# A change to a kernel

A Trainium2 kernel in Tile. Each change is traced through the code before it is run; then its result is given, and at the end why.

## The inputs

From the reference program:

~~~python
kernel_name = 'mk_recurrent_d1_jaxref_r4_78e0d2'
~~~

The reference program's inputs, by name, type and shape:

~~~text
L0_attn_x: float32 [8, 512, 512]
L0_attn_Wq: float32 [512, 512]
L0_attn_Wk: float32 [512, 512]
L0_attn_Wv: float32 [512, 512]
L0_attn_Wo: float32 [512, 512]
L0_attn_Wg1: float32 [512, 32]
L0_attn_Wg2: float32 [32, 512]
L0_attn_norm_weight: float32 [512]
L0_ffn_gate_w: float32 [16, 512]
L0_ffn_Wg: float32 [16, 512, 128]
L0_ffn_Wu: float32 [16, 512, 128]
L0_ffn_Wd: float32 [16, 128, 512]
L0_ffn_sWg: float32 [512, 128]
L0_ffn_sWu: float32 [512, 128]
L0_ffn_sWd: float32 [128, 512]
L0_ffn_shared_gate_w: float32 [512, 1]
~~~

## The kernel

This version passes the check below.

~~~python
from contextlib import ExitStack, contextmanager, nullcontext
import numpy as np
import concourse.bass as bass
import concourse.tile as tile
from concourse import mybir
from concourse._compat import with_exitstack
from concourse.ap import dram_disjoint_views
F32 = mybir.dt.float32
F16 = mybir.dt.float16
I32 = mybir.dt.int32
U32 = mybir.dt.uint32
AF = mybir.ActivationFunctionType
ALU = mybir.AluOpType
AX = mybir.AxisListType
P = 128
B, N, D = 8, 512, 512
H, HD = 16, 32
G, HG = 4, 4
C = 128
NC = N // C
NT = B * NC
KC = D // P
E, F, TOPK = 16, 128, 4
EA = E + 1
RK = HD
Q = 32
LN_EPS, RMS_EPS = 1e-5, 1e-6
BASE = 10000.0
NB = (B * N * TOPK + E * (P - 1)) // P
WE = KC * 2 * F + D
TMP = 4
FIRST = 2
NBQ = -(-NB // 4)
BURST = 16
SWAP = [(i + HD // 2) % HD for i in range(HD)]
def shape_constants():
    f = np.float32
    c = {}
    lam = -(f(2.0) ** (f(-8.0) * (np.arange(H, dtype=f) + f(1.0)) / f(H))).astype(f)
    i = np.arange(C, dtype=f)
    diff = i[None, :] - i[:, None]
    dec = np.exp(lam[None, :, None] * np.maximum(diff, f(0.0))[:, None, :])
    c["dmask"] = np.where(diff[:, None, :] >= 0, dec, f(0.0))
    dq = np.exp(lam[:, None] * (i[None, :] + f(1.0)))
    c["dq"] = np.repeat(dq.reshape(G, HG, 1, C), HD, axis=2).reshape(G, P, C).transpose(1, 0, 2)
    c["dk"] = np.exp(lam[None, :] * (f(C) - f(1.0) - i[:, None]))
    lc = np.exp(lam * f(C))
    c["lamc"] = np.repeat(lc.reshape(G, HG, 1), HD, axis=2).reshape(G, P).T
    half = HD // 2
    theta = (f(BASE) ** (f(-2.0) * np.arange(half, dtype=f) / f(HD))).astype(f)
    ang = (np.arange(N, dtype=f)[None, :] * theta[:, None]).astype(f)
    c["cos"] = np.tile(np.cos(ang), (2 * HG, 1))
    c["sin"] = np.tile(np.concatenate([-np.sin(ang), np.sin(ang)], axis=0), (HG, 1))
    c["ident"] = np.eye(P)
    sel = np.zeros((P, H - HG + Q))
    exp = np.zeros((H, G, P))
    for g in range(G):
        for j in range(HG):
            sel[j * HD : (j + 1) * HD, H - HG + j] = 1.0 / HD
            exp[g * HG + j, g, j * HD : (j + 1) * HD] = 1.0
    c["sel"] = sel
    c["four"] = np.tile(np.eye(Q), (P // Q, P // Q))
    c["fold"] = np.tile(np.eye(Q)[:, :EA], (P // Q, 1))
    c["tri"] = np.triu(np.ones((P, P)), 1)
    c["iota_e"] = np.tile(np.arange(E), (P, 1))
    c["reset"] = np.tile((np.arange(NT) > 0)[None], (P, E)).reshape(P, E * NT)
    out = {k: np.ascontiguousarray(v.reshape(P, -1), dtype=f) for k, v in c.items()}
    out["exp"] = exp.reshape(H, D).astype(f)
    out["iota_b"] = (np.arange(P, dtype=f)[:, None] // Q * NBQ + np.arange(NBQ, dtype=f)).astype(f)
    out["count"] = np.tile(np.repeat(np.arange(NB), BURST), (P, 1)).astype(np.float16)
    out["token"] = (
        np.arange(NT)[None, :] * P + np.arange(P)[:, None] - B * N // 2).astype(np.float16)
    return out
@with_exitstack
def tile_block(ctx: ExitStack, tc: tile.TileContext, a: dict, out: bass.AP):
    nc = tc.nc
    PSUM = bass.MemoryType.PSUM
    x = a["x"]
    dram = ctx.enter_context(tc.tile_pool(name="dram", bufs=1, space=bass.MemoryType.DRAM))
    const = ctx.enter_context(tc.tile_pool(name="const", bufs=1))
    pp = ctx.enter_context(tc.tile_pool(name="pp", bufs=1, space=PSUM))
    def bank(tag, name):
        return pp.tile([P, 512], F32, tag=tag, name=name, bufs={"a": 4, "k": 1, "m": 1, "d": 2}[tag])
    xn_d = dram.tile([B * N, D + E], F32, name="xn_d", tag="xn_d")
    xT_d = [dram.tile([P, KC * N], F32, name=f"xT_d{b}", tag=f"xT_d{b}") for b in range(B)]
    sh_d = [dram.tile([N, D], F32, name=f"sh_d{b}", tag=f"sh_d{b}") for b in range(B)]
    s_d = [dram.tile([N, D], F32, name=f"s_d{b}", tag=f"s_d{b}") for b in range(FIRST)]
    y_d = dram.tile([NB * P, D], F32, name="y_d", tag="y_d")
    def load(pool, name, shape, dt=F32):
        t = pool.tile(shape, dt, tag=name, name=name, bufs=1)
        flat = t if len(shape) == 2 else t.rearrange(
            "p a b -> p (a b)" if len(shape) == 3 else "p a b c -> p (a b c)")
        nc.sync.dma_start(flat, a[name])
        return t
    def load_w(pool, name):
        t = pool.tile([P, KC, D], F32, tag=name, name=name, bufs=1)
        nc.sync.dma_start(t, a[name].rearrange("(k p) n -> p k n", p=P))
        return t
    eps_ln = const.tile([P, 1], F32, tag="eps_ln", name="eps_ln")
    nc.vector.memset(eps_ln, LN_EPS)
    eps_rms = const.tile([P, 1], F32, tag="eps_rms", name="eps_rms")
    nc.vector.memset(eps_rms, RMS_EPS)
    left = ExitStack()
    right = ExitStack()
    ctx.enter_context(left)
    ctx.enter_context(right)
    att = ctx.enter_context(tc.tile_pool(name="att", bufs=1, side="left"))
    scr1 = left.enter_context(tc.tile_pool(name="scr1", bufs=1, side="left"))
    p1 = right.enter_context(tc.tile_pool(name="p1", bufs=1, side="right"))
    xs_of = {}
    def load_x(b):
        t = p1.tile([P, NC, D], F32, tag="x", name=f"x_{b}", bufs=3)
        nc.sync.dma_start(t, x[b].rearrange("(t p) d -> p t d", p=P))
        xs_of[b] = t
    load_x(0)
    ident = load(const, "ident", [P, P])
    rt_w = load(p1, "rt_w", [P, KC, Q])
    fold = load(p1, "fold", [P, EA])
    load_x(1)
    sw = p1.tile([P, WE], F32, tag="sw", name="sw", bufs=1)
    nc.sync.dma_start(sw, a["experts"][:, E, :])
    iota_e = load(p1, "iota_e", [P, E])
    tri = load(p1, "tri", [P, P])
    reset = load(p1, "reset", [P, E * NT])
    token = load(const, "token", [P, NT], F16)
    iota_b = load(p1, "iota_b", [P, NBQ])
    ones = p1.tile([P, P], F32, tag="ones", name="ones")
    nc.vector.memset(ones, 1.0)
    load_x(2)
    wv = load_w(const, "wv")
    wg1 = load(const, "wg1", [P, KC, Q])
    wg2 = load(const, "wg2", [P, P])
    four = load(const, "four", [P, P])
    wge = load(const, "wge", [P, D])
    wk = load_w(const, "wk")
    cos = load(const, "cos", [P, N])
    sin = load(const, "sin", [P, N])
    wq = load_w(const, "wq")
    dk = load(const, "dk", [P, H])
    lamc = load(const, "lamc", [P, G])
    dq = load(const, "dq", [P, G, C])
    dmask = load(const, "dmask", [P, H, C])
    sel = load(const, "sel", [P, H - HG + Q])
    nw = load(const, "nw", [P, G])
    wo = load_w(const, "wo")
    for g in range(G):
        nc.vector.tensor_scalar(wo[:, g, :], wo[:, g, :], nw[:, g : g + 1], None, ALU.mult)
    w4 = p1.tile([P, NT, TOPK], F32, tag="w4", name="w4")
    posi = const.tile([P, TOPK, NT], I32, tag="posi", name="posi")
    sp = const.tile([P, 2, TOPK * NT], F16, tag="slot", name="sp")
    eoff = const.tile([P, 2, NBQ], I32, tag="eoff", name="eoff")
    def of_block(what, i):
        return eoff[i // NBQ * Q : i // NBQ * Q + 1, what, i % NBQ : i % NBQ + 1]
    idx = p1.tile([P, TOPK, NT], F32, tag="idx", name="idx")
    last_pe = []
    @contextmanager
    def on_pe():
        with tc.issue_after(last_pe[-1]) if last_pe else nullcontext():
            yield
        traced = nc.cur_bb.bb.instructions
        last_pe.append(next(
            i for i in reversed(traced) if i.engine == mybir.EngineType.PE))
    xT_of, xT1_of, plT_of, lg_of, h1_of, sg_of = ({} for _ in range(6))
    oh = p1.tile([P, TOPK, E, NT], F32, tag="oh", name="oh")
    mask = p1.tile([P, E, NT], F32, tag="mask", name="mask")
    def norm(b):
        xs = xs_of[b]
        mv = p1.tile([P, NC, 2], F32, tag="mv", name=f"mv_{b}", bufs=2)
        for t in range(NC):
            st = p1.tile([P, 6], F32, tag="st", name=f"st_{b}_{t}", bufs=4)
            nc.vector.bn_stats(st, xs[:, t, :])
            nc.vector.bn_aggr(mv[:, t, :], st)
        rstd = p1.tile([P, NC], F32, tag="rstd", name=f"rstd_{b}", bufs=2)
        nc.scalar.activation(rstd, mv[:, :, 1], AF.Sqrt, bias=eps_ln, scale=1.0)
        nc.vector.reciprocal(rstd, rstd)
        for t in range(NC):
            nc.vector.tensor_scalar(
                xs[:, t, :], xs[:, t, :], mv[:, t, 0:1], rstd[:, t : t + 1],
                ALU.subtract, ALU.mult)
        nc.sync.dma_start(
            xn_d[b * N : (b + 1) * N, :D].rearrange("(t p) d -> p t d", p=P), xs)
    def turn(b):
        xs = xs_of.pop(b)
        if b:
            xT = p1.tile([P, KC, N], F32, tag="xT1", name=f"xT1_{b}", bufs=2)
        else:
            xT = xT_of[b] = att.tile([P, KC, N], F32, tag="xT", name=f"xT_{b}", bufs=1)
        xT1_of[b] = xT
        for k in range(KC):
            ps = bank("a", f"psT_{b}_{k}")
            with on_pe():
                for t in range(NC):
                    nc.tensor.transpose(
                        ps[:, t * P : (t + 1) * P], xs[:, t, k * P : (k + 1) * P], ident)
            nc.scalar.copy(xT[:, k, :], ps)
        if b:
            nc.sync.dma_start(xT_d[b], xT.rearrange("p k n -> p (k n)"))
    def route_1(b):
        plT = bank("a", f"plT_{b}")
        with on_pe():
            for k in range(KC):
                nc.tensor.matmul(
                    plT[k * Q : (k + 1) * Q, :], lhsT=rt_w[:, k, :], rhs=xT1_of[b][:, k, :],
                    start=True, stop=True)
        lT = p1.tile([P, N], F32, tag="lT", name=f"lT_{b}", bufs=1)
        nc.vector.tensor_copy(lT, plT)
        plT_of[b] = lT
    def route_2(b):
        lT = plT_of.pop(b)
        pl = bank("a", f"pl_{b}")
        with on_pe():
            for t in range(NC):
                nc.tensor.matmul(
                    pl[:, t * EA : (t + 1) * EA], lhsT=lT[:, t * P : (t + 1) * P], rhs=fold,
                    start=True, stop=True)
        lg = p1.tile([P, NC, EA], F32, tag="lg", name=f"lg_{b}", bufs=2)
        nc.vector.tensor_copy(lg.rearrange("p t e -> p (t e)"), pl[:, : NC * EA])
        sg = p1.tile([P, NC], F32, tag="sg", name=f"sg_{b}", bufs=2)
        nc.scalar.activation(sg, lg[:, :, E], AF.Sigmoid)
        sg_of[b] = sg
        mx = p1.tile([P, NC, 8], F32, tag="mx", name=f"mx_{b}", bufs=2)
        ix = p1.tile([P, NC, 8], U32, tag="ix", name=f"ix_{b}", bufs=2)
        for t in range(NC):
            nc.vector.max(mx[:, t, :], lg[:, t, :E])
            nc.vector.max_index(ix[:, t, :], mx[:, t, :], lg[:, t, :E])
        bt = slice(b * NC, (b + 1) * NC)
        nc.vector.tensor_copy(
            idx[:, :, bt].rearrange("p r t -> p t r"), ix[:, :, :TOPK])
        e4 = p1.tile([P, NC, TOPK], F32, tag="e4", name=f"e4_{b}", bufs=2)
        nc.vector.tensor_tensor(
            e4, mx[:, :, :TOPK], mx[:, :, 0:1].to_broadcast([P, NC, TOPK]), ALU.subtract)
        nc.scalar.activation(e4, e4, AF.Exp)
        den = p1.tile([P, NC], F32, tag="den", name=f"den_{b}", bufs=2)
        nc.vector.tensor_reduce(den, e4, axis=AX.X, op=ALU.add)
        nc.vector.reciprocal(den, den)
        nc.vector.tensor_tensor(
            w4[:, bt, :], e4, den.unsqueeze(2).to_broadcast([P, NC, TOPK]), ALU.mult)
        for q in range(TOPK):
            nc.vector.tensor_tensor(
                oh[:, q, :, bt], idx[:, q, bt].unsqueeze(1).to_broadcast([P, E, NC]),
                iota_e.unsqueeze(2).to_broadcast([P, E, NC]), ALU.is_equal)
        for q in range(1, TOPK):
            nc.vector.tensor_tensor(
                mask[:, :, bt], mask[:, :, bt] if q > 1 else oh[:, 0, :, bt], oh[:, q, :, bt],
                ALU.add)
    def share_1(b):
        pg = bank("m", f"pg_{b}")
        pu = bank("d", f"pu_{b}")
        for ps, o in ((pg, 0), (pu, F)):
            with on_pe():
                for k in range(KC):
                    nc.tensor.matmul(
                        ps, lhsT=sw[:, k * 2 * F + o : k * 2 * F + o + F],
                        rhs=xT1_of[b][:, k, :], start=(k == 0), stop=(k == KC - 1))
        sl = p1.tile([P, N], F32, tag="sl", name=f"sl_{b}", bufs=2)
        nc.scalar.activation(sl, pg, AF.Silu)
        h = p1.tile([P, N], F32, tag="h1", name=f"h1_{b}", bufs=2)
        nc.vector.tensor_tensor(h, sl, pu, ALU.mult)
        h1_of[b] = h
    def share_2(b):
        h, sg = h1_of.pop(b), sg_of.pop(b)
        xT1_of.pop(b)
        sh = p1.tile([P, NC, D], F32, tag="sh1", name=f"sh1_{b}", bufs=2)
        for t in range(NC):
            py = bank("m" if t % 2 else "d", f"pys_{b}_{t}")
            with on_pe():
                nc.tensor.matmul(
                    py, lhsT=h[:, t * P : (t + 1) * P], rhs=sw[:, KC * 2 * F :],
                    start=True, stop=True)
            if t % 2:
                nc.vector.tensor_scalar(sh[:, t, :], py, sg[:, t : t + 1], None, ALU.mult)
            else:
                nc.scalar.activation(sh[:, t, :], py, AF.Copy, scale=sg[:, t : t + 1])
        nc.sync.dma_start(sh_d[b].rearrange("(t p) d -> p t d", p=P), sh)
    def sort():
        wt = p1.tile([P, NT, E], F32, tag="h1", name="wt", bufs=2)
        wr = p1.tile([P, NT, E], F32, tag="sl", name="wr", bufs=2)
        for r in range(TOPK):
            nc.gpsimd.tensor_tensor(
                wr if r else wt, oh[:, r].rearrange("p e t -> p t e"),
                w4[:, :, r : r + 1].to_broadcast([P, NT, E]), ALU.mult)
            if r:
                nc.gpsimd.tensor_tensor(wt, wt, wr, ALU.add)
        nc.sync.dma_start(xn_d[:, D:].rearrange("(t p) e -> p t e", p=P), wt)
        mf = mask.rearrange("p e t -> p (e t)")
        before = bank("a", "before")
        total = bank("a", "total")
        with on_pe():
            nc.tensor.matmul(total, lhsT=ones, rhs=mf, start=True, stop=True)
            nc.tensor.matmul(before, lhsT=tri, rhs=mf, start=True, stop=True)
        incl = p1.tile([P, E, NT], F32, tag="incl", name="incl")
        fl = incl.rearrange("p e t -> p (e t)")
        nc.vector.tensor_tensor_scan(fl, reset, total, 0.0, ALU.mult, ALU.add)
        ci = p1.tile([P, E], I32, tag="ci", name="ci")
        nc.vector.tensor_scalar(ci, incl[:, :, NT - 1], float(P - 1), None, ALU.add)
        nc.vector.tensor_scalar(ci, ci, 7, None, ALU.logical_shift_right)
        nb = p1.tile([P, E], F32, tag="nb", name="nb")
        nc.vector.tensor_copy(nb, ci)
        end = p1.tile([P, E], F32, tag="end", name="end")
        nc.vector.tensor_tensor_scan(end, ones[:, :E], nb, 0.0, ALU.mult, ALU.add)
        nc.vector.tensor_tensor(nb, end, nb, ALU.subtract)
        nc.vector.tensor_scalar(nb, nb, float(P), None, ALU.mult)
        at = p1.tile([P, E, NT], F32, tag="at", name="at")
        af = at.rearrange("p e t -> p (e t)")
        nc.vector.tensor_tensor(af, fl, total, ALU.subtract)
        nc.vector.tensor_tensor(af, af, before, ALU.add)
        nc.vector.tensor_tensor(at, at, nb.unsqueeze(2).to_broadcast([P, E, NT]), ALU.add)
        oa = p1.tile([P, TOPK, E, NT], F32, tag="x", name="oa", bufs=3)
        for r in range(TOPK):
            nc.vector.tensor_tensor(oa[:, r], oh[:, r], at, ALU.mult)
        pos = p1.tile([P, TOPK, NT], F32, tag="pos", name="pos")
        nc.vector.tensor_reduce(
            pos, oa.rearrange("p r e t -> p r t e"), axis=AX.X, op=ALU.add)
        nc.vector.tensor_copy(posi, pos)
        bl = p1.tile([P, 2, TOPK * NT], I32, tag="bl", name="bl")
        flat = posi.rearrange("p r t -> p (r t)")
        nc.vector.tensor_scalar(bl[:, 0], flat, P - 1, None, ALU.bitwise_and)
        nc.vector.tensor_scalar(bl[:, 1], flat, 7, None, ALU.logical_shift_right)
        nc.vector.tensor_copy(sp, bl)
        cm = p1.tile([P, NBQ, E], F32, tag="cm", name="cm")
        nc.vector.tensor_tensor(
            cm, end.unsqueeze(1).to_broadcast([P, NBQ, E]),
            iota_b.unsqueeze(2).to_broadcast([P, NBQ, E]), ALU.is_le)
        ef = p1.tile([P, NBQ], F32, tag="ef", name="ef")
        nc.vector.tensor_reduce(ef, cm, axis=AX.X, op=ALU.add)
        nc.vector.tensor_scalar(eoff[:, 0], ef, float(E - 1), float(WE), ALU.min, ALU.mult)
        nc.vector.tensor_scalar(eoff[:, 1], ef, float(E - 1), float(D), ALU.min, ALU.add)
    def table(room):
        acc = room[:, :NB]
        free = [2 * NB]
        half = room.bitcast(F16)
        def part(width):
            free[0] += width * BURST
            return half[:, free[0] - width * BURST : free[0]].rearrange(
                "p (q j) -> p q j", j=BURST)
        count = part(NB)
        nc.sync.dma_start(count.rearrange("p q j -> p (q j)"), a["count"])
        homes = [(part(P), part(NB)) for _ in range(2)]
        for i in range(0, TOPK * NT, BURST):
            place, block = homes[i // BURST % 2]
            lists = slice(i, i + BURST)
            nc.vector.tensor_tensor(
                place, count[:, :P], sp[:, 0, lists].unsqueeze(1).to_broadcast([P, P, BURST]),
                ALU.is_equal)
            nc.vector.tensor_tensor(
                place, place, token[:, i % NT :][:, :BURST].unsqueeze(1).to_broadcast(
                    [P, P, BURST]), ALU.mult)
            nc.vector.tensor_tensor(
                block, count, sp[:, 1, lists].unsqueeze(1).to_broadcast([P, NB, BURST]),
                ALU.is_equal)
            yield
            pn = bank("d", f"pn_{i}")
            with on_pe():
                for j in range(BURST):
                    nc.tensor.matmul(
                        pn[:, :NB], lhsT=place[:, :, j], rhs=block[:, :, j], start=(j == 0),
                        stop=(j == BURST - 1))
            if i:
                nc.vector.tensor_tensor(acc, acc, pn[:, :NB], ALU.add)
            else:
                nc.vector.tensor_copy(acc, pn[:, :NB])
        t = const.tile([P, NB], I32, tag="slot", name="slot")
        nc.vector.tensor_scalar(t, acc, float(B * N // 2), None, ALU.add)
        slots.append(t)
    other = []
    def home(b):
        return other[0] if other and (b - FIRST) % 2 else att
    def load_xT(b):
        xT = home(b).tile([P, KC, N], F32, tag="xT", name=f"xT_{b}", bufs=1)
        nc.sync.dma_start(xT.rearrange("p k n -> p (k n)"), xT_d[b])
        xT_of[b] = xT
    slots = []
    scr = [scr1]
    v_of, on_of, kT_of, qT_of, qd_of, sc_of, st_of, g1_of, rs_of, kd_of = ({} for _ in range(10))
    def value(b, t):
        if t == 0:
            v_of[b] = att.tile([P, NC, D], F32, tag="v", name=f"v_{b}", bufs=2)
        pv = bank("d" if t % 2 else "m", f"pv_{b}_{t}")
        with on_pe():
            for k in range(KC):
                nc.tensor.matmul(
                    pv, lhsT=xT_of[b][:, k, t * P : (t + 1) * P], rhs=wv[:, k, :],
                    start=(k == 0), stop=(k == KC - 1))
        nc.scalar.copy(v_of[b][:, t, :], pv)
    def gate_1(b):
        pg1 = bank("a", f"pg1_{b}")
        with on_pe():
            for k in range(KC):
                nc.tensor.matmul(
                    pg1[k * Q : (k + 1) * Q, :], lhsT=wg1[:, k, :], rhs=xT_of[b][:, k, :],
                    start=True, stop=True)
        g1_of[b] = att.tile([P, N], F32, tag="tmp", name=f"g1_{b}", bufs=TMP)
        nc.vector.tensor_copy(g1_of[b], pg1)
    def gate_2(b):
        pf = bank("a", f"pf_{b}")
        with on_pe():
            nc.tensor.matmul(pf, lhsT=four, rhs=g1_of[b], start=True, stop=True)
        g1_of[b] = att.tile([P, N], F32, tag="tmp", name=f"g2_{b}", bufs=TMP)
        nc.vector.tensor_copy(g1_of[b], pf)
    def gate_3(b):
        on_of[b] = home(b).tile([P, G, N], F32, tag="on", name=f"on_{b}", bufs=1)
        g1 = g1_of.pop(b)
        p2s = [bank("a", f"p2_{b}_{g}") for g in range(G)]
        with on_pe():
            for g in range(G):
                gq = slice(g * Q, (g + 1) * Q)
                nc.tensor.matmul(
                    p2s[g], lhsT=wg2[gq, :], rhs=g1[gq, :], start=True, stop=True)
        for g in range(G):
            nc.scalar.activation(on_of[b][:, g, :], p2s[g], AF.Sigmoid)
    def rotated(b, g, n, w):
        ps = bank("m" if n == "k" else "d", f"p{n}_{b}_{g}")
        with on_pe():
            for k in range(KC):
                nc.tensor.matmul(
                    ps, lhsT=w[:, k, g * P : (g + 1) * P], rhs=xT_of[b][:, k, :],
                    start=(k == 0), stop=(k == KC - 1))
        s = att.tile([P, N], F32, tag="tmp", name=f"s{n}_{b}_{g}", bufs=TMP)
        nc.scalar.activation(s, ps, AF.Silu)
        w_ = att.tile([P, N], F32, tag="tmp", name=f"sw{n}_{b}_{g}", bufs=TMP)
        nc.vector.stream_shuffle(w_, s, SWAP)
        r = att.tile([P, N], F32, tag=f"{n}T", name=f"{n}T_{b}_{g}", bufs=2)
        nc.vector.tensor_tensor(r, s, cos, ALU.mult)
        nc.vector.tensor_tensor(w_, w_, sin, ALU.mult)
        nc.vector.tensor_tensor(r, r, w_, ALU.add)
        return r
    def key(b, g):
        kT_of[g] = rotated(b, g, "k", wk)
    def query(b, g):
        qT_of[g] = rotated(b, g, "q", wq)
    def by_token(b, g):
        pk = bank("k", f"pk_{b}_{g}")
        with on_pe():
            for c in range(NC - 1):
                nc.tensor.transpose(
                    pk[:, c * P : (c + 1) * P], kT_of[g][:, c * C : (c + 1) * C], ident)
        kd = scr[0].tile([P, NC - 1, HG, HD], F32, tag="kd", name=f"kd_{b}_{g}")
        nc.vector.tensor_tensor(
            kd, pk[:, : (NC - 1) * P].rearrange("p (c h d) -> p c h d", c=NC - 1, d=HD),
            dk[:, g * HG : (g + 1) * HG].unsqueeze(1).unsqueeze(3).to_broadcast(
                [P, NC - 1, HG, HD]), ALU.mult)
        kd_of[g] = pk[:, (NC - 1) * P :], kd
    def scores(b, g):
        pkv, kd = kd_of.pop(g)
        with on_pe():
            for c in range(NC - 1):
                for j in range(HG):
                    h = g * HG + j
                    nc.tensor.matmul(
                        pkv[j * HD : (j + 1) * HD, c * HD : (c + 1) * HD], lhsT=kd[:, c, j, :],
                        rhs=v_of[b][:, c, h * HD : (h + 1) * HD], start=True, stop=True)
        kT, qT = kT_of.pop(g), qT_of.pop(g)
        sc_of[g] = []
        pss = [bank("a", f"ps_{b}_{g}_{j}") for j in range(HG)]
        with on_pe():
            for c in range(NC):
                cs = slice(c * C, (c + 1) * C)
                for j in range(HG):
                    hs = slice(j * HD, (j + 1) * HD)
                    nc.tensor.matmul(
                        pss[j][:, cs], lhsT=kT[hs, cs], rhs=qT[hs, cs], start=True, stop=True)
        st = scr[0].tile([P, NC - 1, HD], F32, tag="state", name=f"state_{b}_{g}")
        nc.vector.tensor_copy(st[:, 0], pkv[:, :HD])
        for c in range(1, NC - 1):
            nc.vector.scalar_tensor_tensor(
                st[:, c], st[:, c - 1], lamc[:, g : g + 1], pkv[:, c * HD : (c + 1) * HD],
                ALU.mult, ALU.add)
        st_of[g] = st
        qd = scr[0].tile([P, NC - 1, C], F32, tag="qd", name=f"qd_{b}_{g}")
        nc.vector.tensor_tensor(
            qd, qT[:, C:].rearrange("p (c t) -> p c t", t=C),
            dq[:, g].unsqueeze(1).to_broadcast([P, NC - 1, C]), ALU.mult)
        qd_of[g] = qd
        for j in range(HG):
            s = scr[0].tile([P, NC, C], F32, tag="sc", name=f"sc_{b}_{g}_{j}", bufs=4)
            nc.vector.tensor_tensor(
                s, pss[j].rearrange("p (c t) -> p c t", t=C),
                dmask[:, g * HG + j].unsqueeze(1).to_broadcast([P, NC, C]), ALU.mult)
            sc_of[g].append(s)
    def output(b, g):
        po = bank("d", f"po_{b}_{g}")
        st, qd, sc = st_of.pop(g), qd_of.pop(g), sc_of.pop(g)
        with on_pe():
            for c in range(1, NC):
                for j in range(HG):
                    hs = slice(j * HD, (j + 1) * HD)
                    nc.tensor.matmul(
                        po[hs, c * C : (c + 1) * C], lhsT=st[hs, c - 1, :], rhs=qd[hs, c - 1, :],
                        start=(c == 1), stop=False)
            for c in range(NC):
                for j in range(HG):
                    h = g * HG + j
                    nc.tensor.matmul(
                        po[j * HD : (j + 1) * HD, c * C : (c + 1) * C],
                        lhsT=v_of[b][:, c, h * HD : (h + 1) * HD],
                        rhs=sc[j][:, c], start=False, stop=(c == NC - 1))
        nc.vector.tensor_tensor(on_of[b][:, g, :], po, on_of[b][:, g, :], ALU.mult)
    def squares(b):
        pr = bank("a", f"pr_{b}")
        for g in range(G):
            sq = scr[0].tile([P, N], F32, tag="sc", name=f"sq_{b}_{g}", bufs=4)
            nc.scalar.activation(sq, on_of[b][:, g, :], AF.Square)
            with on_pe():
                for c in range(NC):
                    nc.tensor.matmul(
                        pr[c * Q : (c + 1) * Q, :C], lhsT=sel[:, H - HG - g * HG :][:, :Q],
                        rhs=sq[:, c * C : (c + 1) * C], start=(g == 0), stop=(g == G - 1))
        rs = att.tile([P, C], F32, tag="tmp", name=f"rs_{b}", bufs=TMP)
        nc.scalar.activation(rs, pr[:, :C], AF.Sqrt, bias=eps_rms, scale=1.0)
        nc.vector.reciprocal(rs, rs)
        rs_of[b] = rs
    def normed(b):
        pbs = [bank("a", f"pb_{b}_{c}") for c in range(NC)]
        rs = rs_of.pop(b)
        with on_pe():
            for g in range(G):
                for c in range(NC):
                    cq = slice(c * Q, c * Q + H)
                    nc.tensor.matmul(
                        pbs[c][:, g * C : (g + 1) * C], lhsT=wge[cq, g * P : (g + 1) * P],
                        rhs=rs[cq, :], start=True, stop=True)
        for c in range(NC):
            oc = on_of[b][:, :, c * C : (c + 1) * C]
            nc.vector.tensor_tensor(
                oc, oc, pbs[c].rearrange("p (g t) -> p g t", t=C), ALU.mult)
    def project(b, t):
        pw = bank("d", f"pw_{b}_{t}")
        with on_pe():
            for g in range(G):
                nc.tensor.matmul(
                    pw, lhsT=on_of[b][:, g, t * P : (t + 1) * P], rhs=wo[:, g, :],
                    start=(g == 0), stop=(g == G - 1))
        return pw
    def enter(b, step=lambda: None):
        key(b, 0)
        step()
        query(b, 0)
        step()
        key(b, 1)
        step()
        by_token(b, 0)
        query(b, 1)
        step()
    def sequence(b, step, projected, before=None, defer=False):
        n = b + 1 if b + 1 < B else None
        ahead = n is not None and n != FIRST
        def project_tiles(q, ts):
            if q is not None:
                for t in ts:
                    projected(q, t, project(q, t))
                if NC - 1 in ts:
                    on_of.pop(q)
        fill = ([0], [1], [2], [3], [], [], [], []) if n is not None else (
            [], [], [], [0], [1], [], [2], [3])
        for g in range(G):
            scores(b, g)
            step()
            if g + 2 < G:
                key(b, g + 2)
            elif n is not None:
                value(n, 2 * (g - 2))
            if g + 1 < G:
                by_token(b, g + 1)
            project_tiles(before, fill[2 * g])
            step()
            if g + 2 < G:
                query(b, g + 2)
                if g + 3 == G and n is not None and n not in xT_of:
                    load_xT(n)
            elif n is not None and defer:
                (gate_1, gate_2)[g - 2](n)
            if g + 2 == G and n is not None:
                value(n, 1)
            project_tiles(before, fill[2 * g + 1])
            output(b, g)
            step()
        if n is not None:
            if defer:
                gate_3(n)
            value(n, 3)
        v_of.pop(b)
        squares(b)
        step()
        if ahead:
            key(n, 0)
            query(n, 0)
        normed(b)
        step()
        if ahead:
            key(n, 1)
            by_token(n, 0)
            query(n, 1)
        if not defer:
            gates = [gate_1, gate_2, gate_3] if n is not None else []
            for half in ([0, 1], [2, 3], []):
                if gates:
                    gates.pop(0)(n)
                project_tiles(b, half)
        step()
    def spill(b, t, pw):
        s = att.tile([P, D], F32, tag="tmp", name=f"so_{b}_{t}", bufs=TMP)
        nc.scalar.copy(s, pw)
        nc.sync.dma_start(s_d[b][t * P : (t + 1) * P, :], s)
    def first():
        for b in range(B):
            if b + 3 < B:
                load_x(b + 3)
            if b + 2 < B:
                norm(b + 2)
            if b + 1 < B:
                turn(b + 1)
                yield
            route_1(b)
            yield
            share_1(b)
            yield
            route_2(b)
            yield
            share_2(b)
            yield
        yield
        sort()
    norm(0)
    norm(1)
    turn(0)
    pieces = first()
    for _ in range(5):
        next(pieces)
    given = 0
    def along():
        nonlocal given
        given += 5
        while given >= 3:
            given -= 3
            next(pieces, None)
    for t in range(NC):
        value(0, t)
        along()
    gate_1(0)
    gate_2(0)
    gate_3(0)
    along()
    enter(0, along)
    sequence(0, along, spill)
    for _ in pieces:
        pass
    right.close()
    exps = right.enter_context(
        tc.tile_pool(name="exps", bufs=1, side="right", reuse_waits="tile"))
    wexp = exps.tile([P, EA - 1, WE], F32, tag="wexp", name="wexp")
    wflat = wexp.rearrange("p e w -> p (e w)")
    LATE = 4
    for e in range(E - LATE):
        nc.sync.dma_start(wexp[:, e, :], a["experts"][:, e, :])
    filling = table(wflat[:, (E - LATE) * WE :])
    for b in range(1, FIRST):
        at_step = iter(range(99))
        sequence(b, lambda: next(filling, None) if next(at_step) > 1 else None, spill)
    for _ in filling:
        pass
    slot = slots[0]
    for e in range(E - LATE, E):
        nc.sync.dma_start(wexp[:, e, :], a["experts"][:, e, :])
    left.close()
    blkp = left.enter_context(
        tc.tile_pool(name="blkp", bufs=1, side="left", reuse_waits="tile"))
    xg_of, xt_of, off_of, h_of, hT_of, done, gone = {}, {}, {}, {}, {}, [], []
    def gather(i):
        xg = blkp.tile([P, D + E], F32, tag="xg", name=f"xg_{i}", bufs=5)
        nc.gpsimd.indirect_dma_start(
            out=xg, out_offset=None, in_=xn_d,
            in_offset=bass.IndirectOffsetOnAxis(ap=slot[:, i : i + 1], axis=0))
        xg_of[i] = xg
    def transpose_x(i):
        with tc.issue_after(done[-1]) if done else nullcontext():
            _, (off_of[i],) = nc.values_load_multi_w_load_instructions(
                of_block(0, i), engines=[mybir.EngineType.PE], min_val=0,
                max_val=(E - 1) * WE, bass_reorder=False,
                skip_runtime_bounds_check_because="sort() takes the minimum with the last place")
        xg = xg_of[i]
        pt = bank("a", f"pt_{i}")
        for k in range(KC):
            nc.tensor.transpose(
                pt[:, k * P : (k + 1) * P], xg[:, k * P : (k + 1) * P], ident)
        xt = att.tile([P, KC, P], F32, tag="qT" if i % 2 else "kT", name=f"xt_{i}", bufs=2)
        nc.scalar.copy(xt.rearrange("p k t -> p (k t)"), pt)
        xt_of[i] = xt
    def gate_up(i):
        off = off_of[i]
        xt = xt_of.pop(i)
        pg = bank("k" if i % 2 else "m", f"pgu_{i}")
        for k in range(KC):
            nc.tensor.matmul(
                pg[:, : 2 * F], lhsT=xt[:, k, :], rhs=wflat[:, bass.ds(off + k * 2 * F, 2 * F)],
                start=(k == 0), stop=(k == KC - 1))
        sl = blkp.tile([P, F], F32, tag="sl", name=f"slb_{i}")
        nc.scalar.activation(sl, pg[:, :F], AF.Silu)
        nc.vector.tensor_tensor(sl, sl, pg[:, F : 2 * F], ALU.mult)
        h_of[i] = sl
    def transpose_h(i):
        ph = bank("a", f"ph_{i}")
        done.append(nc.tensor.transpose(ph[:, :P], h_of.pop(i), ident).ins)
        hT = blkp.tile([F, P], F32, tag="hT", name=f"hT_{i}")
        nc.vector.tensor_copy(hT, ph[:, :P])
        hT_of[i] = hT
    def down(i):
        py = bank("d", f"py_{i}")
        nc.tensor.matmul(
            py, lhsT=hT_of.pop(i), rhs=wflat[:, bass.ds(off_of.pop(i) + KC * 2 * F, D)],
            start=True, stop=True)
        with tc.issue_after(gone[-1]) if gone else nullcontext():
            _, (at,) = nc.values_load_multi_w_load_instructions(
                of_block(1, i), engines=[mybir.EngineType.DVE], min_val=D,
                max_val=D + E - 1, bass_reorder=False,
                skip_runtime_bounds_check_because="sort() takes the minimum with the last place")
        y = att.tile([P, D], F32, tag="tmp", name=f"y_{i}", bufs=TMP)
        gone.append(nc.vector.tensor_scalar(
            y, py, xg_of.pop(i)[:, bass.ds(at, 1)], None, ALU.mult).ins)
        nc.sync.dma_start(y_d[i * P : (i + 1) * P, :], y)
    for i in range(3):
        gather(i)
    for i in range(2):
        transpose_x(i)
    for i in range(NB + 1):
        if i < NB:
            gate_up(i)
        if i + 2 < NB:
            transpose_x(i + 2)
        if i + 3 < NB:
            gather(i + 3)
        if i:
            down(i - 1)
        if i < NB:
            transpose_h(i)
    left.close()
    right.close()
    scr2 = left.enter_context(
        tc.tile_pool(name="scr2", bufs=1, side="left", reuse_waits="tile"))
    comb = right.enter_context(
        tc.tile_pool(name="comb", bufs=1, side="right", reuse_waits="tile"))
    def behind(engine):
        return tc.issue_after(next(
            i for i in reversed(nc.cur_bb.bb.instructions) if i.engine == engine))
    POOL, DVE, ACT = (
        mybir.EngineType.Pool, mybir.EngineType.DVE, mybir.EngineType.Activation)
    def mixture(b, t):
        g = b * NC + t
        m = comb.tile([P, D], F32, tag="m", name=f"m_{b}_{t}", bufs=12)
        nc.sync.dma_start(m, sh_d[b][t * P : (t + 1) * P, :])
        s = None
        if b < FIRST:
            s = comb.tile([P, D], F32, tag="s", name=f"s_{b}_{t}", bufs=4)
            nc.sync.dma_start(s, s_d[b][t * P : (t + 1) * P, :])
        ys = []
        for r in range(TOPK):
            yg = comb.tile([P, D], F32, tag="yg", name=f"yg_{b}_{t}_{r}", bufs=14)
            with behind(POOL):
                nc.gpsimd.indirect_dma_start(
                    out=yg, out_offset=None, in_=y_d,
                    in_offset=bass.IndirectOffsetOnAxis(ap=posi[:, r, g : g + 1], axis=0))
            ys.append(yg)
            yield
        with behind(POOL):
            nc.gpsimd.tensor_tensor(ys[0], ys[0], ys[1], ALU.add)
        yield
        with behind(POOL):
            nc.gpsimd.tensor_tensor(ys[2], ys[2], ys[3], ALU.add)
        with behind(DVE):
            nc.vector.tensor_tensor(m, m, ys[0], ALU.add)
        yield
        with behind(DVE):
            nc.vector.tensor_tensor(m, m, ys[2], ALU.add)
        yield
        with behind(ACT):
            nc.scalar.activation(m, m, AF.Silu)
        yield
        if s is not None:
            last(b, t, m, s)
        else:
            m_of[b, t] = m
    def last(b, t, m, s):
        xo = comb.tile([P, D], F32, tag="xo", name=f"xo_{b}_{t}", bufs=4)
        nc.sync.dma_start(xo, x[b, t * P : (t + 1) * P, :])
        with behind(DVE):
            nc.vector.tensor_tensor(m, m, s, ALU.mult)
        with behind(POOL):
            nc.gpsimd.tensor_tensor(xo, xo, m, ALU.add)
        nc.sync.dma_start(out[b, t * P : (t + 1) * P, :], xo)
    m_of, active, steps = {}, [], [0, 0]
    waiting = [(q, t) for q in range(FIRST) for t in range(NC)]
    tiles = []
    for b in range(FIRST, B):
        tiles += [(b, t) for t in range(NC)]
        share = -(-len(waiting) // (B - b))
        tiles += waiting[:share]
        waiting = waiting[share:]
    def advance():
        if steps[1] < len(tiles) and steps[0] * 5 >= steps[1] * 12:
            active.append(mixture(*tiles[steps[1]]))
            steps[1] += 1
        steps[0] += 1
        order = active[:]
        while order:
            f = order.pop(0)
            if next(f, f) is f:
                active.remove(f)
            order.reverse()
    def finish(b, t, pw):
        while (b, t) not in m_of:
            advance()
        last(b, t, m_of.pop((b, t)), pw)
    scr[0] = scr2
    other.append(comb)
    enter(FIRST)
    for b in range(FIRST, B):
        if b + 1 < B:
            load_xT(b + 1)
        sequence(b, advance, finish, b - 1 if b > FIRST else None, b + 1 < B)
    while active or steps[1] < len(tiles):
        advance()
    right.close()
    left.close()
def kernel(
    L0_attn_x, L0_attn_Wq, L0_attn_Wk, L0_attn_Wv, L0_attn_Wo, L0_attn_Wg1, L0_attn_Wg2,
    L0_attn_norm_weight, L0_ffn_gate_w, L0_ffn_Wg, L0_ffn_Wu, L0_ffn_Wd, L0_ffn_sWg, L0_ffn_sWu,
    L0_ffn_sWd, L0_ffn_shared_gate_w,
):
    import concourse.bacc as bacc
    from concourse.bass_utils import run_bass_kernel_spmd
    def arr(v):
        return np.asarray(v)
    def by_rows(w):
        w = arr(w)
        lead = w.shape[:-2]
        return np.moveaxis(w.reshape(*lead, KC, P, F), -3, -2)
    def side_by_side(g, u, d):
        gu = np.concatenate([by_rows(g), by_rows(u)], axis=-1)
        return np.concatenate([gu.reshape(*gu.shape[:-2], KC * 2 * F), arr(d)], axis=-1)
    routed = side_by_side(L0_ffn_Wg, L0_ffn_Wu, L0_ffn_Wd)
    shared = side_by_side(L0_ffn_sWg, L0_ffn_sWu, L0_ffn_sWd)
    experts = np.concatenate([routed, shared[None]], axis=0).transpose(1, 0, 2)
    rt = np.zeros((D, Q), dtype=np.float32)
    rt[:, :E] = arr(L0_ffn_gate_w).T
    rt[:, E:EA] = arr(L0_ffn_shared_gate_w)
    given = {
        "x": arr(L0_attn_x), "wq": arr(L0_attn_Wq), "wk": arr(L0_attn_Wk), "wv": arr(L0_attn_Wv),
        "wo": arr(L0_attn_Wo),
        "nw": arr(L0_attn_norm_weight).reshape(G, P).T,
        "rt_w": rt.reshape(KC, P, Q).transpose(1, 0, 2).reshape(P, KC * Q),
        "experts": experts,
        **shape_constants(),
    }
    given["wg1"] = arr(L0_attn_Wg1).reshape(KC, P, RK).transpose(1, 0, 2).reshape(P, KC * RK)
    given["wg2"] = arr(L0_attn_Wg2).reshape(RK, G, P).transpose(1, 0, 2).reshape(G * RK, P)
    wge = np.zeros((P // Q, Q, D), dtype=np.float32)
    wge[:, :H] = given.pop("exp")
    given["wge"] = wge.reshape(P, D)
    nc = bacc.Bacc("TRN2", target_bir_lowering=False, num_devices=1)
    arrays, aps = {}, {}
    for name, v in given.items():
        v = np.ascontiguousarray(v)
        arrays[f"in_{name}"] = v
        aps[name] = nc.dram_tensor(
            f"in_{name}", v.shape, mybir.dt.from_np(v.dtype), kind="ExternalInput").ap()
    out = nc.dram_tensor("out_0", (B, N, D), F32, kind="ExternalOutput").ap()
    with tile.TileContext(nc) as tc:
        tile_block(tc, aps, out)
    r = run_bass_kernel_spmd(nc, [arrays], core_ids=[0])
    return r.results[0]["out_0"]
~~~

## The check

Each version is built for the chip and then run in the instruction-level simulator with its race detector on. The run must end, and the outputs must be finite and agree with the reference within bounds. A version can fail by a data race, a semaphore race, a deadlock, NaN or inf, wrong values, a read of memory that it has not written, or a refusal by the build. The simulator fills memory that was never written with NaN and refuses most reads of bytes that still belong to an earlier tile. Tile gives a tile its slot at its first write; tiles of one tag take their slots in the order in which the code first writes them, while other ready work may be reordered; a deadlock over slots is found when the kernel is built. The race detector takes semaphore waits and drains, with what follows from them, as order. Queue order serves between TensorE's matmuls and transposes, except in the row-tile case below; on another engine it does not order a compute instruction's write after an earlier compute instruction's read, whatever the distance. It also counts as data races, when nothing orders them, two engines on one PSUM bank and 32-partition quadrant, reads included; two matmuls from different row tiles of one tiling mode into one bank and quadrant; and two Pool instructions in which different Q7 cores both read or both write the same 16 partitions, the cores being counted from each operand's start partition. A wait on an engine's compute instruction covers its earlier compute instructions. Most reads of SBUF or PSUM bytes last written under another tensor's name are refused, padding included.

## Change 1, to the kernel above

~~~diff
--- before.py
+++ after.py
@@ -542,22 +542,21 @@
         query(b, 1)
         step()
     def sequence(b, step, projected, before=None, defer=False):
-        n = b + 1 if b + 1 < B else None
-        ahead = n is not None and n != FIRST
+        n = b + 1
+        ahead = n != FIRST
         def project_tiles(q, ts):
             if q is not None:
                 for t in ts:
                     projected(q, t, project(q, t))
                 if NC - 1 in ts:
                     on_of.pop(q)
-        fill = ([0], [1], [2], [3], [], [], [], []) if n is not None else (
-            [], [], [], [0], [1], [], [2], [3])
+        fill = ([0], [1], [2], [3], [], [], [], [])
         for g in range(G):
             scores(b, g)
             step()
             if g + 2 < G:
                 key(b, g + 2)
-            elif n is not None:
+            else:
                 value(n, 2 * (g - 2))
             if g + 1 < G:
                 by_token(b, g + 1)
@@ -565,19 +564,18 @@
             step()
             if g + 2 < G:
                 query(b, g + 2)
-                if g + 3 == G and n is not None and n not in xT_of:
+                if g + 3 == G and n not in xT_of:
                     load_xT(n)
-            elif n is not None and defer:
+            elif defer:
                 (gate_1, gate_2)[g - 2](n)
-            if g + 2 == G and n is not None:
+            if g + 2 == G:
                 value(n, 1)
             project_tiles(before, fill[2 * g + 1])
             output(b, g)
             step()
-        if n is not None:
-            if defer:
-                gate_3(n)
-            value(n, 3)
+        if defer:
+            gate_3(n)
+        value(n, 3)
         v_of.pop(b)
         squares(b)
         step()
@@ -591,11 +589,82 @@
             by_token(n, 0)
             query(n, 1)
         if not defer:
-            gates = [gate_1, gate_2, gate_3] if n is not None else []
-            for half in ([0, 1], [2, 3], []):
-                if gates:
-                    gates.pop(0)(n)
+            for gate, half in ((gate_1, [0, 1]), (gate_2, [2, 3]), (gate_3, [])):
+                gate(n)
                 project_tiles(b, half)
+        step()
+    def last_sequence(b, step, projected, before):
+        pbs_of, sums = {}, []
+        def squares_of(g):
+            sq = scr[0].tile([P, N], F32, tag="sq", name=f"sq_{b}_{g}", bufs=2)
+            nc.scalar.activation(sq, on_of[b][:, g, :], AF.Square)
+            pr = bank("k" if g + 1 == G else "a", f"pr_{b}_{g}")
+            with on_pe():
+                for c in range(NC):
+                    nc.tensor.matmul(
+                        pr[c * Q : (c + 1) * Q, :C], lhsT=sel[:, H - HG - g * HG :][:, :Q],
+                        rhs=sq[:, c * C : (c + 1) * C], start=True, stop=True)
+            rs = att.tile([P, C], F32, tag="tmp", name=f"rs_{b}_{g}", bufs=TMP)
+            nc.scalar.activation(rs, pr[:, :C], AF.Sqrt, bias=eps_rms, scale=1.0)
+            nc.vector.reciprocal(rs, rs)
+            rs_of[g] = rs
+        def normed_of(g):
+            rs = rs_of.pop(g)
+            pbs = [bank(tag, f"pb_{b}_{g}_{c}")
+                   for c, tag in enumerate("mddk" if g + 1 == G else "aaaa")]
+            with on_pe():
+                for c in range(NC):
+                    cq = slice(c * Q, c * Q + H)
+                    nc.tensor.matmul(
+                        pbs[c][:, :C], lhsT=wge[cq, g * P : (g + 1) * P], rhs=rs[cq, :],
+                        start=True, stop=True)
+            for c in range(NC):
+                oc = on_of[b][:, g, c * C : (c + 1) * C]
+                nc.vector.tensor_tensor(oc, oc, pbs[c][:, :C], ALU.mult)
+        def add_up(t, groups):
+            if t == len(sums):
+                sums.append(bank("a", f"pw_{b}_{t}"))
+            with on_pe():
+                for g in groups:
+                    nc.tensor.matmul(
+                        sums[t], lhsT=on_of[b][:, g, t * P : (t + 1) * P], rhs=wo[:, g, :],
+                        start=(g == 0), stop=(g == G - 1))
+        def project_before(t):
+            projected(before, t, project(before, t))
+        for g in range(G):
+            scores(b, g)
+            step()
+            if g + 2 < G:
+                key(b, g + 2)
+            if g > 1:
+                project_before(2 * g - 3)
+            if g:
+                squares_of(g - 1)
+            if g + 1 < G:
+                by_token(b, g + 1)
+            step()
+            if g + 2 < G:
+                query(b, g + 2)
+            if g in (1, 2):
+                project_before(2 * g - 2)
+                normed_of(g - 1)
+            output(b, g)
+            step()
+        add_up(0, (0, 1))
+        normed_of(G - 2)
+        add_up(1, (0, 1))
+        squares_of(G - 1)
+        step()
+        add_up(2, (0, 1))
+        add_up(0, (2,))
+        add_up(1, (2,))
+        normed_of(G - 1)
+        step()
+        add_up(3, (0, 1, 2))
+        add_up(2, (2,))
+        for t in range(NC):
+            add_up(t, (3,))
+            projected(b, t, sums[t])
         step()
     def spill(b, t, pw):
         s = att.tile([P, D], F32, tag="tmp", name=f"so_{b}_{t}", bufs=TMP)
@@ -783,19 +852,22 @@
         nc.sync.dma_start(xo, x[b, t * P : (t + 1) * P, :])
         with behind(DVE):
             nc.vector.tensor_tensor(m, m, s, ALU.mult)
-        with behind(POOL):
-            nc.gpsimd.tensor_tensor(xo, xo, m, ALU.add)
+        if b + 1 == B and t % 2:
+            with behind(DVE):
+                nc.vector.tensor_tensor(xo, xo, m, ALU.add)
+        else:
+            with behind(POOL):
+                nc.gpsimd.tensor_tensor(xo, xo, m, ALU.add)
         nc.sync.dma_start(out[b, t * P : (t + 1) * P, :], xo)
     m_of, active, steps = {}, [], [0, 0]
     waiting = [(q, t) for q in range(FIRST) for t in range(NC)]
     tiles = []
     for b in range(FIRST, B):
         tiles += [(b, t) for t in range(NC)]
-        share = -(-len(waiting) // (B - b))
-        tiles += waiting[:share]
-        waiting = waiting[share:]
+        tiles += waiting[:2]
+        waiting = waiting[2:]
     def advance():
-        if steps[1] < len(tiles) and steps[0] * 5 >= steps[1] * 12:
+        if steps[1] < len(tiles) and steps[0] * 10 >= steps[1] * 21:
             active.append(mixture(*tiles[steps[1]]))
             steps[1] += 1
         steps[0] += 1
@@ -815,7 +887,9 @@
     for b in range(FIRST, B):
         if b + 1 < B:
             load_xT(b + 1)
-        sequence(b, advance, finish, b - 1 if b > FIRST else None, b + 1 < B)
+            sequence(b, advance, finish, b - 1 if b > FIRST else None, True)
+        else:
+            last_sequence(b, advance, finish, b - 1)
     while active or steps[1] < len(tiles):
         advance()
     right.close()
~~~

### Trace

1. The hunks in order.
   - `sequence` loses its `n is None` branches, so `n = b + 1` always.
   - `last_sequence` is new. It uses per-group `squares_of` (tag `sq` in `scr[0]`, banks `a`/`k`), `normed_of` (banks `aaaa` or `mddk`), `add_up` (four `a` banks in `sums`) and `project_before`.
   - `last` moves the odd-tile add of batch 7 from Pool to DVE.
   - The tile list takes `waiting[:2]` per batch, and the pacing goes from 12/5 to 21/10 steps per tile.
   - The driver sends b=7 to `last_sequence`.

2. Who calls `sequence`? b=0, b=1, and b=2..6 through `if b + 1 < B`. So n is at most 7. For b=1, n == FIRST, so `ahead` is false. For b=6, `defer` is True, so `gate_3(7)`, `value(7, 3)`, `key(7,0)`, `query(7,0)`, `key(7,1)`, `by_token(7,0)` and `query(7,1)` are all traced. `last_sequence(7)` therefore finds kT, qT, kd, v and `on_of[7]` filled. No removed branch is still needed.

3. Key and query order in `last_sequence`: g=0 makes key 2, by_token 1, query 2. g=1 makes key 3, by_token 2, query 3. g=2 makes by_token 3. Each precedes its `scores`. The batch 6 projections: g=1 gives t=0; g=2 gives t=1 (2*2-3), then t=2 (2*2-2); g=3 gives t=3. All four are done once. `on_of.pop` is missing for 6 and 7, but `xT_of` is never popped either while its bufs=1 tag rotates, so a dictionary reference does not hold a slot.

4. Does the per-group norm give the same numbers? `sel` is 44 wide; at g=0 the slice is 12..43 and its head columns land at 0..3; at g=3 the slice is 0..31 and they land at 12..15. Every `pr` quadrant is written with `start=True`; rows of other groups are 0, and Sqrt with `eps_rms` then reciprocal gives 1000. In `normed_of`, `wge[cq, g * P : (g + 1) * P]` has ones only in rows 4g+j, so 1000 meets 0. All 128 rows of `rs` and columns :C are written, and only `pbs[c][:, :C]` is read. The values match and are finite.

5. Order of on-tile accesses: `output(g)` writes `on_of[:, g]`, `squares_of(g)` reads it raw in the next trip, and `normed_of(g)` scales it after that. For g=2 squares come in trip 3 and the norm after the loop; for g=3 both are after the loop. `add_up` uses groups 0,1 (normed in trips 1 and 2), group 2 after `normed_of(2)`, group 3 after `normed_of(3)`. Each t receives 0,1,2,3 exactly once: t=3 as (0,1,2) then (3). `start` falls only on g=0, and each sum owns a bank, so no other `first_mm` clears its bits; the Trainium skill's PSUM page confines that clearing to the written bank and quadrants.

6. Tag `a` has 4 slots. `add_up(0, (0, 1))` takes one and keeps it to the end. `normed_of(2)` then wants four. Can the fourth, `pb_7_2_3`, ever get a slot? The first three take the free ones. `pb_7_2_0` is read by one DVE multiply whose inputs are its own matmul and on-group 2, already squared. Nothing makes that multiply wait on the c=3 matmul, since `on_pe` ties PE instructions only to the previous PE block. It runs and frees a bank, and slots come from a free pool. Were allocation strictly circular, the slot would be that of `sums[0]` and the build would lock; the documented allocator is a free pool. Closed, with some residue.

7. Next, `sums[1]`, `sums[2]` and `sums[3]` follow with all pb banks released: four sums, four slots. `squares_of(3)` uses `k`, whose previous `pk_7_3` is freed by the state update in `scores(7,3)`. `normed_of(3)` uses m, d, d, k: m was last a key bank, d held `pw_6_3` and `po_7_3`, both read by DVE, and k held `pr_7_3`, read by Sqrt before `rs` exists. None of these waits on a later line.

8. Row tiles: the four `pb` matmuls start at partitions 0, 32, 64, 96 and go to four different banks. When `pb_7_2_3` reuses `pb_7_2_0`'s bank, a DVE read stands between the two. `pr` matmuls use K=128 and four column quadrants. Reuse of `pss` banks goes through DVE reads. There is no bank conflict between PE and a reader at a slot handover, since each handover waits for the reader.

9. Space: `sq` adds 4096 bytes. Const sums to about 53024. Att: xT 8192 + on 8192 + v 16384 + tmp 8192 + kT/qT 8192 = 49152. Scr2: 1536 + 384 + 1536 + 8192 + 4096 = 15744. Comb: (12 + 4 + 14 + 4) * 2048 + 16384 = 86016. The total is 203936 against about 208 KiB, leaving about 9 KB.

10. Slots of `m` (12) under the faster pacing. Tile k starts at step ceil(2.1k) and finishes 9 advances later; a sequence has 15 steps. Batch starts: k = 0, 6, 12, 18, 24, 28. At step 16, before `finish(2,0)`, k=0..7 are started: 8 held. At step 61, before `finish(5,0)`, k=18..21 and 24..28 are held: 9. In `last_sequence`, `finish(6,0)` comes at step 80 with k=24..31 held: 8. The limit of 12 is never met. The `yg` peak is about 7 of 14. k=31 starts at 66 and is done at 74, so `finish(7, t)` never starves. `waiting` has 8 tiles, taken 2+2+2+2, so no spilled tile is dropped.

11. Other tags: `tmp` has 4 slots, and in `last_sequence` `rs` is held across at most one query's `s` and `w_`, whose releases are earlier lines. `sq` alternates two slots, freed by PE reads. `xo`: the DVE add has both operands in SBUF at partition 0, float32, legal. It reads `m` just written by DVE; Tile tracks that dependence and places the wait, as the Trainium skill's VectorE page requires for a same-engine read-after-write. The store to `out` then waits on DVE.

12. Cycles through `behind`: the edges point only to the last traced instruction of the same engine, hence backwards. `finish` reads `sums[t]` after its g=3 matmul, and later `add_up` calls touch other banks.

13. Weighing: no access lacks its order, values agree, and space holds. The riskiest new access is the fourth `a` bank in `normed_of(G - 2)` while `sums[0]` is held; the line `nc.vector.tensor_tensor(oc, oc, pbs[c][:, :C], ALU.mult)` frees bank c=0 for it. A pass is expected, with a slot deadlock there as the leftover risk.

Verdict before the run: it passes the check (chance of passing: 84 in 100).

### Result

The version passed the check.

## Why change 1 passed

A near version deadlocked:

~~~text
DeadlockException: Deadlock detected!
Tile xo_7_0_11602 (needed by I-11603, InstDMACopy from kernel.py::852) is waiting for a slot of tag 'xo' of pool 'comb' (bufs=4); all of that tag's slots are held by xo_6_0_11284, xo_6_1_11382, xo_6_2_11408, xo_6_3_11506.
Tile qd_7_2_11367 (needed by I-11368, InstTensorTensor from kernel.py::470) is waiting for a slot of tag 'qd' of pool 'scr2' (bufs=1); all of that tag's slots are held by qd_7_1_11227.
Tile sq_7_0_11250 (needed by I-11251, InstActivation from kernel.py::600) is waiting for a slot of tag 'sc' of pool 'scr2' (bufs=4); all of that tag's slots are held by sc_7_1_0_11229, sc_7_1_1_11231, sc_7_1_2_11233, sc_7_1_3_11235.
[cut]
~~~

From that version to this one:

~~~diff
--- before.py
+++ after.py
@@ -597,5 +597,5 @@
         pbs_of, sums = {}, []
         def squares_of(g):
-            sq = scr[0].tile([P, N], F32, tag="sc", name=f"sq_{b}_{g}", bufs=4)
+            sq = scr[0].tile([P, N], F32, tag="sq", name=f"sq_{b}_{g}", bufs=2)
             nc.scalar.activation(sq, on_of[b][:, g, :], AF.Square)
             pr = bank("k" if g + 1 == G else "a", f"pr_{b}_{g}")
~~~

The easiest place to break is `squares_of(g - 1)`, traced between `scores(b, g)` and `output(b, g)`. In trip 1, `scores(7, 1)` has filled all four `sc` slots, and their last readers are the matmuls of `output(7, 1)`. The matmuls of `squares_of(0)` come earlier in the code, and `on_pe` issues each later PE block behind the previous one.

The near version took `sq_7_0` from tag `sc`. The Square needs a slot, the `pr` matmuls need the Square, `output(7, 1)` is queued behind those matmuls, and only that output frees `sc_7_1_0` to `sc_7_1_3`. The message names this slot wait and its four holders. The link through PE order comes from the code, as the printed message is cut. `qd_7_2` waiting on `qd_7_1` fits, since `output(7, 1)` also reads that tile; the `xo` wait is likely downstream.

The line that holds is `tag="sq", name=f"sq_{b}_{g}", bufs=2`: the square needs no slot that `output` must free, and `sq` slots are freed by `pr` matmuls alone. The old `squares(b)` may share `sc`, because `sequence` calls it after every `output`. The deciding rule, that a slot returns only after all accessors of its tile, is how Tile releases tiles; the message shows only that the slots are still held. The near version gives no program.

On a chip. No chip run of this version is shown, and a pass in the simulator leaves that open.

The trace in hindsight. The forecast was right, but the main risk was passed over. Step 11 has the decisive tile, "`sq` alternates two slots, freed by PE reads", which is true, yet no step asks what sharing `sc` across `output` would do. Step 13 names the fourth `a` bank as riskiest; the near run failed on `sc` instead. False in step 10: "finishes 9 advances later"; a tile ends on its ninth advance, eight after its start, as 66 to 74 shows. The other recounts hold: 203936 bytes, about 8,900 free, and 8, 9 and 8 held `m` tiles. The pass settles step 6's doubt about circular slots as far as the build goes; that step rested on the free-pool description.

To carry over. When per-group work moves ahead of the matmuls that release a shared tag, and PE blocks are chained in code order, check that its scratch tile does not need a slot which only a later PE block frees.
